# A change to a kernel

A Trainium2 kernel in raw Bass. Each change is traced through the code before it is run; then its result is given, and at the end why.

## The inputs

The reference program's inputs, by name, type and shape:

~~~text
x: float32 [2, 512, 128]
cond_1024: float32 [2, 128]
L0_cond_wi: float32 [128, 128]
L0_cond_ni: float32 [128]
L0_cond_wf: float32 [128, 128]
L0_cond_nf: float32 [128]
L0_cond_wg: float32 [128, 128]
L0_cond_ng: float32 [128]
L0_cond_wo: float32 [128, 128]
L0_cond_no_: float32 [128]
L0_cond_gn: float32 [128]
L0_cond_wm1: float32 [1024, 128]
L0_cond_nm1: float32 [128]
L0_cond_wm2: float32 [128, 512]
L0_cond_nm2: float32 [512]
L0_cond_wa0: float32 [128, 128]
L0_cond_na0: float32 [128]
L0_cond_wa1: float32 [1152, 128]
L0_cond_na1: float32 [128]
L0_cond_wa2: float32 [128, 576]
L0_cond_na2: float32 [576]
L0_cond_wa3: float32 [768, 128]
L0_cond_ba3: float32 [768]
L0_cond_na3: float32 [128]
L0_cond_wr: float32 [768]
L0_cond_wa4: float32 [768, 768]
L0_cond_ba4: float32 [768]
L0_cond_na4: float32 [768]
L1_cond_Wqkv: float32 [128, 384]
L1_cond_Wproj: float32 [128, 128]
L1_cond_bproj: float32 [128]
L1_cond_W1: float32 [128, 512]
L1_cond_b1: float32 [512]
L1_cond_W2: float32 [512, 128]
L1_cond_b2: float32 [128]
L1_cond_g1: float32 [128]
L1_cond_be1: float32 [128]
L1_cond_g2: float32 [128]
L1_cond_be2: float32 [128]
L1_cond_Wada: float32 [128, 768]
L1_cond_bada: float32 [768]
~~~

## The kernel

This version passes the check below. Parts that the changes do not touch are left out, as marked.

~~~python
from contextlib import ExitStack
import numpy as np
import concourse.bass as bass
import concourse.mybir as mybir
FP32 = mybir.dt.float32
BF16 = mybir.dt.bfloat16
ALU = mybir.AluOpType
ACT = mybir.ActivationFunctionType
AX = mybir.AxisListType
P = 128
B = 2
L = 512
D = 128
NT = L // P
H = 16
HD = D // H
MLP = 4 * D
ADA = 576
ADAC = -(-ADA // P)
OUT6 = 6 * D
OC = OUT6 // P
MAGIC = 12582912.0
CLIP = 1e-5
BF16_ONES = 1.0 + 2.0 ** -9 - 2.0 ** -16
BIG = -1e30
def _spans(*items):
    at, out = 0, {}
    for name, width in items:
        out[name] = (at, at + width)
        at += width
    return out, at
# ... lines 32 to 42 stand in the diff
W4_ROUND = (0, 1, 2, 5)
W4_STEPS = (3, 4)
MAIN = ["wi", "wf", "wg", "wo", "wm1", "wm2"]
WCOL = {n: i for i, n in enumerate(["wa0", "wa1", "wa2", "wa3", "wi", "wf", "wg", "wo", "wm1", "wm2", "wa4"])}
WCOUNT = {"wa0": D * D, "wa1": 2 * ADA * D, "wa2": D * ADA, "wa3": OUT6 * D, "wi": D * D, "wf": D * D,
          "wg": D * D, "wo": D * D, "wm1": 2 * MLP * D, "wm2": D * MLP, "wa4": OUT6 * OUT6}
Q_PART = [0, 0, 0, 1, 2, 1]
# ... lines 50 to 52 left out
ROWS = P // 2
# ... lines 54 to 57 left out
HP = 2 * PICKED
# ... lines 59 to 75 left out
ATT_BANKS = (7, 2)
PROJ_BANKS = (4, 3)
XHAT_BANKS = (5, 6)
W1_BANKS = ((7, 4, 5, 0), (2, 3, 0, 2))
W2_BANKS = (1, 4)
E_OLD = {1: 3, 5: 4}
E_NEW = {7: 0, 9: 1, 11: 2}
# ... lines 83 to 97 stand in the diff
def build(nc, x, cond_w, wa4, cond_rows, main_w, l1_w, bcast_rows, cols, rows1, consts, out):
    with ExitStack() as ctx:
        def allocator(stack):
            return lambda name, shape, dt=FP32: stack.enter_context(nc.sbuf_tensor(name, shape, dt))
        ps = ctx.enter_context(nc.psum_tensor("ps", [P, 8 * 512], FP32))
        def bank(i, n=1):
            return ps[:, i * 512:(i + n) * 512]
        sb = allocator(ctx)
        k_f = sb("k_f", [P, KC_N])
        k_b = sb("k_b", [P, KC_N], BF16)
        ones = sb("ones", [P, P])
        unused = sb("unused", [P, 3])
        mhalf = sb("mhalf", [P, 8])
        lw = sb("lw", [P, LW_N])
        ccol = sb("ccol", [P, CC_N])
# ... lines 113 to 152 left out
        junk = mt("junk", [P, 2 * ADA])
        wsum = mt("wsum", [P, 16])
        wmean = mt("wmean", [P, 16])
        whalf = mt("whalf", [P, 2, 16])
        wraw = mt("wraw", [P, 16])
# ... lines 158 to 161 left out
        ct = allocator(cond)
        crow = ct("crow", [B, CR_N])
        cw = ct("cw", [P, CW_N])
        cwq = ct("cwq", [P, CW_N], BF16)
        w4 = ct("w4", [P, OC, OUT6])
        w4q = ct("w4q", [P, OC, OUT6], BF16)
        cu = ct("cu", [B, OUT6])
# ... lines 169 to 174 stand in the diff
        mw = ct("mw", [P, MW_N])
        cond.close()
        mlp = ExitStack()
        lt = allocator(mlp)
        mx = [lt(f"mx{b}", [P, NT, D]) for b in range(B)]
        u3 = [lt(f"u3{b}", [P, 3, NT, D]) for b in range(B)]
        xq3 = [lt(f"xq3{b}", [P, 3, L], BF16) for b in range(B)]
# ... lines 182 to 191 left out
        PT = [sb("PT0", [P, 5, 1024])]
# ... lines 193 to 197 left out
        S = {n: ctx.enter_context(nc.semaphore(n)) for n in SEMAPHORES}
# ... lines 199 to 202 left out
        ident = k_f[:, slice(*KC["ident"])]
# ... lines 204 to 206 left out
        def half_rows(j, n=ROWS):
            first = j // 2 * ROWS
# ... lines 209 to 211 left out
        def tok(t, n=D):
            return slice(t * n, (t + 1) * n)
        def tiles(b):
            return slice(b * NT, (b + 1) * NT)
        def over_tiles(v):
            return v.unsqueeze(1).to_broadcast([P, NT, v.shape[-1]])
        def brow_of(name):
            return brow[:, slice(*BR[name])]
        def crow_of(name, n=None):
            a, z = CR[name]
            return crow[:, a:z if n is None else a + n]
        def par_of(b, i):
            return over_tiles(par[:, b, i * D:(i + 1) * D])
        def cs_of(k, i, j=1):
            return cs[:, k, i:i + j]
        def mean_of(name, p=P):
            return wmean[0:p, WCOL[name]:WCOL[name] + 1]
        def weights(name, c=None):
            a, z = (CW if name in CW else MW)[name]
            n = {"wa2": D, "wm2": D}.get(name, z - a)
# ... lines 232 to 238 stand in the diff
            skip = HP if b == 0 else 0
            for want in wanted:
                queue.wait_ge((S["part0"], S["part1"], S["part2"])[want], 2 * b + i + 1)
                for slot in [s for s, p in enumerate(parts) if p == want]:
                    for half in range(2):
                        first = half * ROWS + slot * HD
                        queue.dma_start(stack[first:first + HD, skip:, :],
# ... lines 246 to 248 left out
        def _(sp):
            sp.dma_start(crow[:, :], cond_rows).then_inc(S["ld_rows"], 16)
            for i, name in enumerate(("wa0", "wa1", "wa2", "wa3")):
                sp.dma_start(cw[:, slice(*CW[name])], cond_w[:, slice(*CW[name])]).then_inc(ld_cw[i], 16)
                if i == 0:
                    sp.dma_start(k_f[:, :], consts).then_inc(S["ld_const"], 16)
                    sp.dma_start(ccol[:, :], cols).then_inc(S["ld_col"], 16)
# ... lines 256 to 262 left out
            sp.dma_start(brow[:, :], bcast_rows.to_broadcast([P, BR_N])).then_inc(S["ld_bcast"], 16)
# ... lines 264 to 282 left out
        def _(pool):
            nc.gpsimd.memset(ones[:, :], 1.0).then_inc(S["consts_set"], 1)
            nc.gpsimd.memset(mhalf[:, :], -0.5).then_inc(S["consts_set"], 1)
            nc.gpsimd.memset(cu[:, :], 0.0).then_inc(S["consts_set"], 1)
            for b in range(B):
                nc.gpsimd.memset(KS[b][:, :, :].bitcast(FP32), BF16_ONES).then_inc(S["stack_init"], 1)
            pool.wait_ge(S["consts_set"], 3)
            def root(r, v):
                return nc.gpsimd.tensor_tensor(r, v, mhalf[0:v.shape[0], 0:v.shape[-1]], ALU.pow)
            def low(dst, src, name):
                c = WCOL[name]
                nc.gpsimd.tensor_scalar(dst, src, whalf[:, 1, c:c + 1], None, ALU.is_lt).then_inc(S["low_ready"], 1)
            def c_root(n, k):
                pool.wait_ge(S["c_mean"], n + 1)
                root(cs_of(k, 2), cs_of(k, 1)).then_inc(S["c_root"], 1)
            c_root(0, 0)
            nc.gpsimd.memset(picks[:, :, :, :, :].bitcast(FP32), 0.0).then_inc(S["picks_init"], 1)
            c_root(1, 1)
            pool.wait_ge(S["half_ready"], 2)
            for name in ("wa2", "wa3"):
                a, z = CW[name]
                low(cwq[:, a:z], cw[:, a:z], name)
            c_root(2, 2)
            c_root(3, 3)
# ... lines 307 to 314 stand in the diff
            for b in range(B):
                pool.wait_ge(S["mx_ready"], b + 1)
                nc.gpsimd.tensor_tensor(u3[b][:, 2, :, :], mx[b][:, :, :], over_tiles(brow_of("ng")), ALU.mult
                                        ).then_inc(S["ug_ready"], 1)
            for stage in range(3):
                if stage == 2:
# ... lines 321 to 323 left out
                for b in range(B):
                    pool.wait_ge(S["m_mean"], B * stage + b + 1)
                    root(rms[b][:, stage, :], vms[b][:, stage, :]).then_inc(S["m_root"], 1)
                if stage == 0:
                    pool.wait_ge(S["mod_copied"], 2)
# ... lines 329 to 340 left out
            for b in range(B):
                pool.wait_ge(S["ln_var"], B + b + 1)
                root(rstd[:, tiles(b)], veps[:, tiles(b)]).then_inc(S["ln_root"], 1)
            for stage in range(3, 5):
# ... lines 345 to 348 left out
                if stage == 4:
                    for t in range(NT):
                        for b in range(B):
                            pool.wait_ge(S["prod_ready"], B * t + b + 1)
                            nc.gpsimd.tensor_tensor(uh[b][:, t, :], prod[b][t % 2][:, :], brow_of("nm2"), ALU.mult
                                                    ).then_inc(S["uh_raw"], 1)
                for b in range(B):
                    pool.wait_ge(S["m_mean"], B * stage + b + 1)
                    root(rms[b][:, stage, :], vms[b][:, stage, :]).then_inc(S["m_root"], 1)
            for b in range(B):
                pool.wait_ge(S["ln_var"], 2 * B + b + 1)
                root(rstd[:, tiles(b)], veps[:, tiles(b)]).then_inc(S["ln_root"], 1)
            pool.wait_ge(S["x2_ready"], B)
            pool.wait_ge(S["ln_root"], 3 * B)
            for b in range(B):
                nc.gpsimd.memset(V1[b][:, :, :, HD:HD + 1], 1.0).then_inc(S["v_ones"], 1)
# ... lines 365 to 368 left out
            for b in range(B):
                nc.gpsimd.tensor_tensor(xs[:, tiles(b), :], xs[:, tiles(b), :], over_tiles(bproj_g[:, b, :]), ALU.add
                                        ).then_inc(S["biased"], 1)
            def split_maxima(n):
# ... lines 373 to 378 left out
                nc.gpsimd.tensor_tensor(left, nm, pt[:, :, :, 0, :], ALU.subtract).then_inc(S["nm_left"], 1)
# ... lines 380 to 386 left out
            for b in range(B):
                pool.wait_ge(S["ln_var"], 3 * B + b + 1)
                root(rstd[:, tiles(b)], veps[:, tiles(b)]).then_inc(S["ln_root"], 1)
                pool.wait_ge(S["xhat_ready"], B + b + 1)
                nc.gpsimd.tensor_tensor(xs[:, tiles(b), :], xs[:, tiles(b), :], over_tiles(b2_g[:, b, :]), ALU.add
                                        ).then_inc(S["biased"], 1)
        @block.scalar
        def _(act):
            def magnitudes(src, name, c=0):
                nc.scalar.activation(junk[:, 0:src.shape[-1]], src, ACT.Abs,
                                     accum_out=wsum[:, WCOL[name] + c:WCOL[name] + c + 1]
                                     ).then_inc(S["wsum_ready"], 1)
            def load_table(fn, i):
                nc.scalar.activation(unused[:, i:i + 1], ones[:, 0:1], fn)
            act.wait_ge(S["consts_set"], 3)
            act.wait_ge(S["ld_rows"], 16)
            nc.scalar.activation(cy[:, 0:D], crow_of("c"), ACT.Silu).then_inc(S["silu_c"], 1)
            act.wait_ge(S["ld_col"], 16)
            nc.scalar.activation(scT[:, :], ccol[:, slice(*CC["cT"])], ACT.Silu).then_inc(S["silu_c"], 1)
            act.wait_ge(S["silu_c"], 1)
            nc.scalar.activation(junk[0:B, 0:D], cy[:, 0:D], ACT.Square, accum_out=cs_of(0, 0)).then_inc(S["c_ssq"], 1)
            for i, name in enumerate(("wa0", "wa1", "wa2", "wa3")):
                act.wait_ge(ld_cw[i], 16)
                act.wait_ge(S["c_ssq"], 1)
                if i:
                    act.wait_ge(S["wsum_ready"], i)
                magnitudes(cw[:, slice(*CW[name])], name)
            act.wait_ge(S["c_row"], 1)
            act.wait_ge(S["wsum_ready"], 4)
            nc.scalar.activation(junk[0:B, 0:D], cy[:, 0:D], ACT.Square, accum_out=cs_of(1, 0)
                                 ).then_inc(S["c_ssq"], 1)
            act.wait_ge(S["c_ssq"], 2)
            for c in range(3):
                act.wait_ge(ld_w4[0], 16)
                act.wait_ge(S["wsum_ready"], 4 + c)
                magnitudes(w4[:, c, :], "wa4", c)
            act.wait_ge(S["c_mm"], 2)
            act.wait_ge(S["c_scale"], 2)
            nc.scalar.activation(cg[:, 0:ADA], bank(1, 3)[0:B, 0:ADA], ACT.Silu, scale=cs_of(1, 7)
                                 ).then_inc(S["c_gate"], 1)
            act.wait_ge(S["c_row"], 2)
            act.wait_ge(S["wsum_ready"], 7)
            nc.scalar.activation(junk[0:B, 0:ADA], cy[:, 0:ADA], ACT.Square, accum_out=cs_of(2, 0)
                                 ).then_inc(S["c_ssq"], 1)
            act.wait_ge(S["c_ssq"], 3)
            for c in range(3, OC):
                act.wait_ge(ld_w4[1], 16)
                act.wait_ge(S["wsum_ready"], 4 + c)
                magnitudes(w4[:, c, :], "wa4", c)
            act.wait_ge(S["c_row"], 3)
            act.wait_ge(S["wsum_ready"], 10)
            nc.scalar.activation(junk[0:B, 0:D], cy[:, 0:D], ACT.Square, accum_out=cs_of(3, 0)
                                 ).then_inc(S["c_ssq"], 1)
            act.wait_ge(S["c_ssq"], 4)
            def round4(c):
                nc.scalar.activation(w4[:, c, :], w4[:, c, :], ACT.Copy, bias=MAGIC, scale=winv[:, 10:11]
                                     ).then_inc(S["w4_magic"], 1)
                act.wait_ge(S["w4_magic"], W4_ROUND.index(c) + 1)
                nc.scalar.activation(w4q[:, c, :], w4[:, c, :], ACT.Copy, bias=-MAGIC).then_inc(S["w4_rounded"], 1)
            act.wait_ge(S["inv_ready"], 1)
            round4(W4_ROUND[0])
            round4(W4_ROUND[1])
            act.wait_ge(S["ld_mainw"], 16)
# ... lines 450 to 465 stand in the diff
            for i in range(4, 6):
                act.wait_ge(S["wsum_ready"], 10 + i)
                magnitudes(mw[:, slice(*MW[MAIN[i]])], MAIN[i])
            for i, name in enumerate(MAIN):
                a, z = MW[name]
                act.wait_ge(S["inv_ready"], 2 if i < 4 else 3)
                nc.scalar.activation(mw[:, a:z], mw[:, a:z], ACT.Copy, bias=MAGIC, scale=winv[:, WCOL[name]:WCOL[name] + 1]
                                     ).then_inc(S["main_magic"], 1)
            for i, name in enumerate(MAIN):
                a, z = MW[name]
                act.wait_ge(S["main_magic"], i + 1)
                nc.scalar.activation(mwq[:, a:z], mw[:, a:z], ACT.Copy, bias=-MAGIC).then_inc(S["main_rounded"], 1)
            act.wait_ge(S["wsum_ready"], 16)
            act.wait_ge(S["gate_pe"], 1)
            nc.scalar.activation(gates[:, :, :, :].rearrange("p i b d -> p (i b d)"), bank(5), ACT.Copy
                                 ).then_inc(S["mod_copied"], 1)
            ssqs = [0]
            def squares(src, b, stage, width=D, ts=range(NT)):
                ring = 4 if width == D else 2
                for t in ts:
# ... lines 486 to 489 left out
                    nc.scalar.activation(junk[:, at:at + width], src(t), ACT.Square,
                                         accum_out=ssq[b][:, stage, t:t + 1]).then_inc(S["m_ssq"], 1)
                    ssqs[0] += 1
            def to_columns(dst, src, n):
                act.wait_ge(S["m_tr"], n + 1)
                nc.scalar.activation(dst, src, ACT.Copy, bias=-MAGIC).then_inc(S["m_xq"], 1)
# ... lines 496 to 506 left out
            for b in range(B):
# ... lines 508 to 515 left out
                act.wait_ge(S["fT_pe"], b + 1)
                nc.scalar.activation(fT[b][:, :], bank(4 * b + 2), ACT.Copy).then_inc(S["fT_ready"], 1)
# ... lines 518 to 520 left out
            for i, parts in enumerate((Q_PART, K_PART)):
                for p in range(3):
                    slots = [s for s, q in enumerate(parts) if q == p]
                    step = slots[1] - slots[0] if len(slots) > 1 else 1
                    for half in range(2):
                        dst = picks[:, i, p, :, half * ROWS:(half + 1) * ROWS].rearrange("c h (s d) -> c h s d", d=HD)
                        src = ident_b[:, half * ROWS:half * ROWS + HP * HD].rearrange("c (d h) -> c h d", h=HP)
# ... lines 528 to 536 left out
            def quantise(b, stage, dst):
                act.wait_ge(S["minv_ready"], B * (stage - 1) + b + 1)
                for t in range(NT // 2, NT):
                    nc.scalar.activation(dst[:, t, :], dst[:, t, :], ACT.Copy, bias=MAGIC,
                                         scale=minv[b][:, 0, t:t + 1]
                                         ).then_inc(S["uh_ready_act" if stage == 4 else "m_q_act"], 1)
# ... lines 543 to 575 left out
            for b in range(B):
                act.wait_ge(S["uhT_pe"], b + 1)
# ... lines 578 to 580 left out
            def modulate_columns(b, i):
                act.wait_ge(S["xhatT_pe"], B * i + b + 1)
                src = bank((1, XHAT_BANKS[b])[i])
                nc.scalar.activation(xmT[b][:, :], src, ACT.Identity, bias=scol[:, i, b:b + 1],
                                     scale=gcol[:, i, b:b + 1]).then_inc(S["xmT_ready"], 1)
            def columns_of_attention(b):
                act.wait_ge(S["atT_pe"], b + 1)
                nc.scalar.activation(xmT[b][:, :], bank(ATT_BANKS[b]), ACT.Copy).then_inc(S["atT_ready"], 1)
# ... lines 589 to 600 left out
            for b in range(B):
# ... lines 602 to 614 left out
                act.wait_ge(S["v_pe"], b + 1)
                nc.scalar.activation(V1[b][:, :, :, 0:HD].rearrange("p t h d -> p (t h) d"),
                                     bank(0).rearrange("p (n d) -> p n d", d=HD), ACT.Copy
                                     ).then_inc(S["v_ready"], 1)
# ... lines 619 to 628 left out
            def copy_values(n):
                act.wait_ge(S["pv_pe"], n + 1)
                if n >= 2:
                    act.wait_ge(S["at_pe"], n - 1)
# ... lines 633 to 659 left out
            def gelu(b):
                for c in range(MLP // P):
                    act.wait_ge(S["w1_pe"], 4 * b + c + 1)
# ... lines 663 to 669 left out
        def _(dve):
            seq = [0]
            def then(ins):
                seq[0] += 1
                ins.then_inc(S["dve_seq"], 1)
                dve.wait_ge(S["dve_seq"], seq[0])
            def later(ins):
                seq[0] += 1
                ins.then_inc(S["dve_seq"], 1)
            def settle():
                dve.wait_ge(S["dve_seq"], seq[0])
            V = nc.vector
            def means(first, n, total, i):
                cols = slice(first, first + n)
                a = KC["count"][0]
                dve.wait_ge(S["wtot_pe"], total)
                if first == 10:
                    then(V.tensor_reduce(wraw[:, cols], bank(7)[:, 10:10 + OC], AX.X, ALU.add))
                src = wraw if first == 10 else bank(4 if first == 4 else 7)
                then(V.tensor_tensor(wraw[:, cols], src[:, cols], k_f[:, a + first:a + first + n], ALU.mult))
                V.tensor_scalar(wmean[:, cols], wraw[:, cols], CLIP, None, ALU.max)
                V.tensor_scalar(whalf[:, 0, cols], wraw[:, cols], CLIP, 0.5, ALU.max, ALU.mult)
                V.tensor_scalar(whalf[:, 1, cols], wraw[:, cols], CLIP, -0.5, ALU.max, ALU.mult
                                ).then_inc(S["half_ready"], 1)
                dve.wait_ge(S["half_ready"], i)
            def high(dst, src, name, lows):
                c = WCOL[name]
                if lows:
                    dve.wait_ge(S["low_ready"], lows)
                then(V.scalar_tensor_tensor(dst, src, whalf[:, 0, c:c + 1], dst, ALU.is_gt, ALU.subtract))
            def ternary(dst, src, name):
                c = WCOL[name]
                then(V.tensor_scalar(dst, src, whalf[:, 1, c:c + 1], None, ALU.is_lt))
                high(dst, src, name, 0)
            def clip4(c):
                dve.wait_ge(S["w4_rounded"], W4_ROUND.index(c) + 1)
                then(V.tensor_scalar(w4q[:, c, :], w4q[:, c, :], -1.0, 1.0, ALU.max, ALU.min))
            def high4(c):
                high(w4q[:, c, :], w4[:, c, :], "wa4", 2 + W4_STEPS.index(c) + 1)
            def ln_stats(ts, eps):
                for t in ts:
                    V.bn_stats(bnst[:, t, :], xs[:, t, :]).then_inc(S["dve_seq"], 1)
                    seq[0] += 1
                dve.wait_ge(S["dve_seq"], seq[0])
                for t in ts:
                    V.bn_aggr(bnmv[:, t, :], bnst[:, t, :]).then_inc(S["dve_seq"], 1)
                    seq[0] += 1
                dve.wait_ge(S["dve_seq"], seq[0])
# ... lines 718 to 732 left out
            def c_mean(k, n, i, eps):
                dve.wait_ge(S["c_ssq"], i)
                V.tensor_scalar(cs_of(k, 1), cs_of(k, 0), 1.0 / n, eps, ALU.mult, ALU.add).then_inc(S["c_mean"], 1)
            def c_quantise(k, i):
                n, chunks, _, w, _, _ = COND[k]
                then(V.tensor_reduce(cs_of(k, 3), cu[:, 0:n], AX.X, ALU.max, apply_absolute_value=True))
                dve.wait_ge(S["c_root"], i)
                then(V.scalar_tensor_tensor(cs_of(k, 4), cs_of(k, 1), CLIP / 127, cs_of(k, 2), ALU.mult, ALU.mult))
                then(V.scalar_tensor_tensor(cs_of(k, 5), cs_of(k, 3), 1.0 / 127, cs_of(k, 4), ALU.mult, ALU.max))
                then(V.reciprocal(cs_of(k, 6), cs_of(k, 5)))
                V.tensor_scalar(cq[:, 0:chunks * P], cu[:, 0:chunks * P], cs_of(k, 6), MAGIC, ALU.mult, ALU.add
                                ).then_inc(S["c_q"], 1)
            def row_done(ins, i):
                ins.then_inc(S["c_row"], 1)
                dve.wait_ge(S["c_row"], i)
            def c_scale(k):
                n, chunks, _, w, _, _ = COND[k]
                V.scalar_tensor_tensor(cs_of(k, 7), cs_of(k, 5), mean_of(w, B), cs_of(k, 2), ALU.mult, ALU.mult
                                       ).then_inc(S["c_scale"], 1)
            def c_columns(k):
                chunks = COND[k][1]
                dve.wait_ge(S["c_tr"], k + 1)
                V.tensor_scalar(cxq[:, 0:chunks, :].rearrange("p c b -> p (c b)"), bank(6)[:, 0:chunks * B],
                                MAGIC, None, ALU.subtract).then_inc(S["c_xq"], 1)
            dve.wait_ge(S["silu_c"], 1)
            dve.wait_ge(S["consts_set"], 3)
            then(V.tensor_tensor(cu[:, 0:D], cy[:, 0:D], crow_of("na0"), ALU.mult))
# ... lines 760 to 762 left out
            V.tensor_copy(k_b[:, :], k_f[:, :]).then_inc(S["masks_ready"], 1)
# ... lines 764 to 768 left out
            dve.wait_ge(S["c_mm"], 1)
            dve.wait_ge(S["c_scale"], 1)
            row_done(V.tensor_scalar(cy[:, 0:D], bank(0)[0:B, 0:D], cs_of(0, 7), None, ALU.mult), 1)
            then(V.tensor_tensor(cu[:, 0:D], cy[:, 0:D], crow_of("na1"), ALU.mult))
# ... lines 773 to 781 left out
            dve.wait_ge(S["c_mm"], 2)
            dve.wait_ge(S["c_gate"], 1)
            row_done(V.scalar_tensor_tensor(cy[:, 0:ADA], bank(1, 3)[0:B, ADA:2 * ADA], cs_of(1, 7),
                                            cg[:, 0:ADA], ALU.mult, ALU.mult), 2)
            then(V.tensor_tensor(cu[:, 0:ADA], cy[:, 0:ADA], crow_of("na2", ADA), ALU.mult))
            c_mean(2, ADA, 3, 1e-8)
            c_quantise(2, 3)
            c_scale(2)
            c_columns(2)
            high(weights("wa3"), cw[:, slice(*CW["wa3"])], "wa3", 2)
            means(10, 1, 3, 3)
            V.reciprocal(winv[:, 10:11], wmean[:, 10:11]).then_inc(S["inv_ready"], 1)
            dve.wait_ge(S["c_mm"], 3)
            dve.wait_ge(S["c_scale"], 3)
            row_done(V.tensor_scalar(cy[:, 0:D], bank(0)[0:B, 0:D], cs_of(2, 7), None, ALU.mult), 3)
            then(V.tensor_tensor(cu[:, 0:D], cy[:, 0:D], crow_of("na3"), ALU.mult))
            c_mean(3, D, 4, 1e-8)
# ... lines 799 to 831 stand in the diff
                dve.wait_ge(S["c_mm"], 5 + b)
                V.scalar_tensor_tensor(par[:, b, :], bank(2 * b, 2)[:, 0:OUT6], dq4[:, b:b + 1], brow_of("ba4"),
                                       ALU.mult, ALU.add).then_inc(S["par_ready"], 1)
                dve.wait_ge(S["par_ready"], b + 1)
            def modulate(b, i):
                then(V.scalar_tensor_tensor(mx[b][:, :, :], par_of(b, i + 1), 1.0, xhat[:, tiles(b), :],
                                            ALU.add, ALU.mult))
                V.tensor_tensor(mx[b][:, :, :], mx[b][:, :, :], par_of(b, i), ALU.add).then_inc(S["mx_ready"], 1)
            def m_mean(b, stage, width=D, eps=1e-8):
                dve.wait_ge(S["m_ssq"], (B * stage + b + 1) * NT if width == D else B * NT * (stage + 1) - (B - 1 - b))
                V.tensor_scalar(vms[b][:, stage, :], ssq[b][:, stage, :], 1.0 / width, eps, ALU.mult, ALU.add
# ... lines 843 to 888 left out
            dve.wait_ge(S["mod_copied"], 2)
            then(V.tensor_tensor(modc[:, :, :], modraw[:, :].rearrange("p (i b) -> p i b", b=B),
                                 ccol[:, slice(*CC["bada"])].unsqueeze(2).to_broadcast([P, 4, B]), ALU.add))
            for i in range(2):
                g = ccol[:, CC["g"][0] + i:CC["g"][0] + i + 1]
                be = ccol[:, CC["be"][0] + i:CC["be"][0] + i + 1]
                V.tensor_scalar(gcol[:, i, :], modc[:, 2 * i + 1, :], 1.0, g, ALU.add, ALU.mult)
                then(V.tensor_scalar(scol[:, i, :], modc[:, 2 * i + 1, :], 1.0, be, ALU.add, ALU.mult))
                V.tensor_tensor(scol[:, i, :], scol[:, i, :], modc[:, 2 * i, :], ALU.add).then_inc(S["mod_ready"], 1)
# ... lines 898 to 903 left out
            for b in range(B):
# ... lines 905 to 907 left out
                V.scalar_tensor_tensor(orow[b][:, :, :], fg[b][:, 1, :, :], 1.0, fg[b][:, 0, :, :],
                                       ALU.subtract, ALU.mult).then_inc(S["ni_ready"], 1)
                dve.wait_ge(S["sig_ready"], 3 * b + 3)
                silu(b, 2)
                V.tensor_tensor(fg[b][:, 2, :, :], fg[b][:, 2, :, :], over_tiles(brow_of("gn")), ALU.mult
                                ).then_inc(S["g_ready"], 1)
            for b in range(B):
                dve.wait_ge(S["fT_ready"], b + 1)
# ... lines 916 to 920 left out
            for b in range(B):
                dve.wait_ge(S["m_root"], B + b + 1)
                dve.wait_ge(S["g_ready"], b + 1)
# ... lines 924 to 976 left out
            for t in range(NT + 1):
                for b in range(B):
                    if t < NT:
                        dve.wait_ge(S["sg_ready"], B * t + b + 1)
                        dve.wait_ge(S["m_dq"], B * 2 + b + 1)
                        if t >= 2:
                            dve.wait_ge(S["m_ssq"], 4 * B * NT + B * (t - 2) + b + 1)
                            dve.wait_ge(S["uh_raw"], B * (t - 2) + b + 1)
# ... lines 985 to 987 left out
                    if t >= 1:
                        dve.wait_ge(S["uh_raw"], B * (t - 1) + b + 1)
                        later(V.tensor_reduce(amax[b][:, 0, t - 1:t], uh[b][:, t - 1, :], AX.X, ALU.max,
                                              apply_absolute_value=True))
# ... lines 992 to 994 left out
            for b in range(B):
                m_steps(b, 4)
                for t in range(NT // 2):
                    V.tensor_scalar(uh[b][:, t, :], uh[b][:, t, :], minv[b][:, 0, t:t + 1], MAGIC,
                                    ALU.mult, ALU.add).then_inc(S["uh_ready"], 1)
                m_scales(b, 4, ["wm2"])
            def gated_copies(b):
                dve.wait_ge(S["uhT_pe"], b + 1)
# ... lines 1003 to 1015 left out
            def split_rest(b):
                for i in range(2):
                    dve.wait_ge(S["part0"], 2 * b + i + 1)
                    V.scalar_tensor_tensor(rest[b][i][:, :], bank(2 + i), QK_SCALE[i], part[b][i][0][:, :],
                                           ALU.mult, ALU.subtract).then_inc(S["rest_ready"], 1)
# ... lines 1021 to 1028 left out
            for low in range(2):
                dve.wait_ge(S["picked_pe"], 2 * low + 2)
                V.tensor_scalar(KS[0][:, slot_head(0, low), :], bank(5 + 2 * low),
                                k_f[:, KC["kone"][0]:KC["kone"][1]], None, ALU.add).then_inc(S["picked_dve"], 1)
            def row_maxima(n, i):
# ... lines 1034 to 1039 left out
                V.tensor_reduce(negmax[n % 2][:, qt, h0:h0 + nh],
                                bank(S_BANKS[k % 3])[:, 0:nh * w].rearrange("p (h w) -> p h w", w=w),
                                AX.X, ALU.max, negate=True).then_inc(S["s_used"], 1)
            def divide(n):
                b, g = divmod(n, NG)
                dve.wait_ge(S["at_pe"], n + 1)
                src = bank(6).rearrange("p (n w) -> p n w", w=32)
                then(V.reciprocal(rden[n % 2][:, :, :], src[:, :, HD:HD + 1]))
                V.tensor_tensor(attn[b][:, :, g * HG * HD:(g + 1) * HG * HD].rearrange("p t (h d) -> p t h d", d=HD),
                                src[:, :, 0:HD].rearrange("p (t h) d -> p t h d", h=HG),
                                rden[n % 2][:, :, :].rearrange("p (t h) d -> p t h d", h=HG)
                                .to_broadcast([P, NT, HG, HD]), ALU.mult).then_inc(S["attn_ready"], 1)
            def add_attention(b):
                dve.wait_ge(S["pr_pe"], b + 1)
                dve.wait_ge(S["biased"], b + 1)
# ... lines 1055 to 1073 left out
            for b in range(B):
                dve.wait_ge(S["w2_pe"], b + 1)
                dve.wait_ge(S["biased"], B + b + 1)
                src = (bank(W2_BANKS[0]).rearrange("p (t d) -> p t d", d=D),
                       bank(W2_BANKS[1], NT).rearrange("p (t d) -> p t d", t=NT)[:, :, 0:D])[b]
                V.tensor_tensor(xs[:, tiles(b), :], xs[:, tiles(b), :], src, ALU.add
                                ).then_inc(S["y_ready"], 1)
        @block.tensor
        def _(pe):
            T = nc.tensor
            def totals(first, n, sums):
                pe.wait_ge(S["wsum_ready"], sums)
                bk = 4 if first == 4 else 7
                T.matmul(bank(bk)[:, first:first + n], ones[:, :], wsum[:, first:first + n], start=True, stop=True
                         ).then_inc(S["wtot_pe"], 1)
            def c_transpose(k):
                pe.wait_ge(S["c_q"], k + 1)
                for c in range(COND[k][1]):
                    ins = T.transpose(bank(6)[:, c * B:(c + 1) * B], cq[:, tok(c)], ident[0:B, 0:B])
                ins.then_inc(S["c_tr"], 1)
            def c_product(k):
                n, chunks, _, w, n_out, bk = COND[k]
                pe.wait_ge(S["c_xq"], k + 1)
                for a in range(0, n_out, 512):
                    z = min(a + 512, n_out)
                    for c in range(chunks):
                        ins = T.matmul(bank(bk + a // 512)[0:B, 0:z - a], cxq[:, c, :], weights(w, c)[:, a:z],
                                       start=(c == 0), stop=(c == chunks - 1))
                ins.then_inc(S["c_mm"], 1)
            pe.wait_ge(S["consts_set"], 3)
            pe.wait_ge(S["ld_const"], 16)
            totals(0, 2, 2)
            c_transpose(0)
            c_product(0)
            totals(2, 2, 4)
            c_transpose(1)
            c_product(1)
# ... lines 1111 to 1139 stand in the diff
                        ins = T.matmul(bank(2 * b + a // 512)[:, 0:z - a], cxq[:, c, b:b + 1].to_broadcast([P, P]),
                                       w4q[:, c, a:z], start=(c == 0), stop=(c == OC - 1))
                ins.then_inc(S["c_mm"], 1)
            a = LW["Wada"][0]
            g0 = R1["bgate"][0]
            for i, j in enumerate((2, 5)):
                for b in range(B):
                    dst = bank(5)[:, (2 * i + b) * D:(2 * i + b + 1) * D]
                    T.matmul(dst, scT[:, b:b + 1].to_broadcast([P, P]), lw[:, a + j * D:a + (j + 1) * D],
                             start=True, stop=False)
                    ins = T.matmul(dst, ones[0:1, :], row1[:, g0 + i * D:g0 + (i + 1) * D], start=False, stop=True)
            ins.then_inc(S["gate_pe"], 1)
            def to_columns(dst, src, done):
                for t in range(NT):
                    ins = T.transpose(dst[:, tok(t)], src(t), ident)
# ... lines 1155 to 1159 left out
            pe.wait_ge(S["mod_copied"], 2)
# ... lines 1161 to 1201 left out
            def gated_columns(b, ts):
                half = NT // 2
                for t in ts:
                    if t < half:
                        pe.wait_ge(S["uh_ready"], half * b + t + 1)
                    else:
                        pe.wait_ge(S["uh_ready_act"], half * b + t - half + 1)
                    for c in range(MLP // P):
                        ins = T.transpose(bank(4 * b + c)[:, tok(t)], uh[b][:, t, tok(c)], ident)
                if ts[-1] == NT - 1:
                    ins.then_inc(S["uhT_pe"], 1)
# ... lines 1213 to 1229 left out
            def project_rows(b):
# ... lines 1231 to 1238 left out
                if b:
                    pe.wait_ge(S["v_ready"], 1)
# ... lines 1241 to 1243 left out
                ins.then_inc(S["v_pe"], 1)
# ... lines 1245 to 1322 left out
            def values(n, kt):
# ... lines 1324 to 1328 left out
                for j in range(HG):
                    s, at = p_at(j, kt)
                    src = PT[n % 2][:, s, at:at + L - kt * P]
# ... lines 1332 to 1338 left out
            def columns_of_attention(b):
                pe.wait_ge(S["attn_ready"], NG * (b + 1))
                to_columns(bank(ATT_BANKS[b]), lambda t: attn[b][:, t, :], S["atT_pe"])
            def projection(b):
                pe.wait_ge(S["gated"], 4 * B)
                pe.wait_ge(S["atT_ready"], b + 1)
# ... lines 1345 to 1351 left out
            def up(b, cs):
                pe.wait_ge(S["xmT_ready"], B + b + 1)
                a = LW["W1"][0]
                for c in cs:
                    T.matmul(bank(W1_BANKS[b][c]), lw[:, a + c * P:a + (c + 1) * P], xmT[b][:, :],
                             start=True, stop=True).then_inc(S["w1_pe"], 1)
# ... lines 1358 to 1397 left out
            ins.then_inc(S["w2_pe"], 1)
# ... lines 1399 to 1405 left out
            ins.then_inc(S["w2_pe"], 1)
def kernel(**inputs):
# ... lines 1408 to 1417 left out
    def rows2(v):
        return _np.broadcast_to(v, (B, v.shape[-1]))
# ... lines 1420 to 1423 left out
    qkv = _np.concatenate([qk, qkv[:, 2][:, heads].reshape(D, D)], 1)
    wproj = a["L1_Wproj"].reshape(H, HD, D)[heads].reshape(D, D)
    sel = _np.zeros((B, B * P), f32)
    for b in range(B):
        sel[b, b * P:(b + 1) * P] = 1.0
    i = _np.arange(P)
    lo, hi = i % (P // 2), P // 2 + i % (P // 2)
    eye = _np.eye(P, dtype=f32)
    mask_q = _np.where(i[None] > i[:, None], f32(BIG), f32(0))
    mask_k = _np.where(i[:, None] > i[None], f32(BIG), f32(0))
    counts = _np.array([1.0 / WCOUNT[name] for name in WCOL] + [0.0] * (16 - len(WCOL)), f32)
    packed = {
        "x": a["x"].reshape(B * NT, P, D).transpose(1, 0, 2).reshape(P, -1),
# ... lines 1437 to 1449 stand in the diff
                                   (i % ROWS >= SROWS).astype(f32)[:, None]], 1),
    }
    nc = _bacc.Bacc("TRN2", target_bir_lowering=False, num_devices=1)
    arrays, args = {}, []
    for name, v in packed.items():
        v = _np.ascontiguousarray(v)
# ... lines 1456 to 1461 left out
    return _np.ascontiguousarray(got.reshape(P, B * NT, D).transpose(1, 0, 2).reshape(B, L, D))
~~~

## The check

Each version is built for the chip and then run in the instruction-level simulator with its race detector on. The run must end, and the outputs must be finite and agree with the reference within bounds. A version can fail by a data race, a semaphore race, a deadlock, NaN or inf, wrong values, a read of memory that it has not written, or a refusal by the build. The simulator fills memory that was never written with NaN and refuses most reads of bytes that still belong to an earlier tile. The race detector takes semaphore waits and drains, with what follows from them, as order. Queue order serves between TensorE's matmuls and transposes, except in the row-tile case below; on another engine it does not order a compute instruction's write after an earlier compute instruction's read, whatever the distance. It also counts as data races, when nothing orders them, two engines on one PSUM bank and 32-partition quadrant, reads included; two matmuls from different row tiles of one tiling mode into one bank and quadrant; and two Pool instructions in which different Q7 cores both read or both write the same 16 partitions, the cores being counted from each operand's start partition. A wait on an engine's compute instruction covers its earlier compute instructions. Most reads of SBUF or PSUM bytes last written under another tensor's name are refused, padding included.

## Change 1, to the kernel above

~~~diff
--- before.py
+++ after.py
@@ -32,11 +32,11 @@
 CW, CW_N = _spans(("wa0", D), ("wa1", 2 * ADA), ("wa2", ADAC * D), ("wa3", OUT6))
 MW, MW_N = _spans(("wi", D), ("wf", D), ("wg", D), ("wo", D), ("wm1", 2 * MLP), ("wm2", MLP))
 LW, LW_N = _spans(("Wada", OUT6), ("Wqkv", 3 * D), ("Wproj", D), ("W1", MLP), ("W2", MLP), ("Wqk0", 2 * D))
-CR, CR_N = _spans(("c", D), ("na0", D), ("na1", D), ("na2", ADAC * P), ("na3", D), ("ba3", OUT6),
-                  ("wr", OUT6), ("na4", OUT6), ("sel", 2 * P))
+CR, CR_N = _spans(("c", D), ("na0", D), ("na1", D), ("na2", ADAC * P), ("na3", D), ("sel", 2 * P))
 BR, BR_N = _spans(("ni", D), ("nf", D), ("ng", D), ("gn", D), ("no", D), ("nm1", D), ("nm2", MLP),
                   ("ba4", OUT6), ("bproj", D), ("b2", D))
-CC, CC_N = _spans(("cT", B), ("g", 2), ("be", 2), ("b1", 4), ("bada", 4))
+CC, CC_N = _spans(("cT", B), ("g", 2), ("be", 2), ("b1", 4), ("bada", 4),
+                  ("ba3", OC), ("wr", OC), ("na4", OC))
 R1, R1_N = _spans(("bgate", 2 * D))
 KC, KC_N = _spans(("ident", P), ("pickLo", P), ("pickHi", P), ("maskQlo", P), ("maskQhi", P // 2),
                   ("maskKlo", P // 2), ("maskKhi", P), ("count", 16), ("kone", 1))
@@ -83,15 +83,15 @@
 PV_AT = {6: (0, 1, 3), 10: (2,)}
 PV_SLOTS = {0: 2, 1: 4, 3: 4, 2: 5}
 SEMAPHORES = [
-    "atT_pe", "atT_ready", "at_pe", "attn_ready", "biased", "c_gate", "c_mean", "c_mm", "c_q", "c_root", "c_row",
-    "c_scale", "c_ssq", "c_tr", "c_xq", "consts_set", "dq4_pe", "dve_seq", "fT_pe", "fT_ready", "g_ready",
+    "atT_pe", "atT_ready", "at_pe", "attn_ready", "biased", "c_gate", "c_mean", "c_sq", "c_sum", "c_mx", "c_mxb", "s3_pe", "c_mm", "c_q", "c_root", "c_row",
+    "c_scale", "c_ssq", "c_tr", "c_xq", "consts_set", "dve_seq", "fT_pe", "fT_ready", "g_ready",
     "gate_pe", "gated", "gelu_ready", "h_ready", "half_ready", "hrow_pe", "inv_ready", "ld_bcast", "ld_col",
     "ld_const", "ld_l1", "ld_mainw", "ld_rows", "ld_x", "ln_bias", "ln_root", "xhat_mid", "ln_var", "low_ready", "m_dq", "m_mean", "m_mm",
     "m_q", "m_q_act", "m_root", "m_ssq", "m_tr", "m_xq", "main_magic", "main_ready", "main_rounded", "masks_ready",
     "minv_ready", "mod_copied", "mod_pe", "mod_ready", "mx_ready", "niT_pe", "ni_ready", "nm_copied", "nm_hi", "nm_left", "nm_mid", "nm_ready", "o_ready",
     "p_ready", "par_ready", "part0", "part1", "part2", "pr_pe", "prod_ready", "pv_pe", "pv_ready", "qk_pe",
     "rest_ready", "picks_init", "picks_ready", "picked_pe", "picked_act", "picked_dve", "s_pe", "s_used", "sg_ready", "sig_ready", "silu_c", "st_pe", "stack_init", "stored", "ug_ready",
-    "uhT_pe", "uh_raw", "uh_ready", "uh_ready_act", "v_ones", "v_pe", "v_ready", "w1_pe", "w2_pe", "w4_magic",
+    "uhT_pe", "uh_raw", "uh_ready", "uh_ready_act", "v_ones", "v_pe", "v_ready", "w1_pe", "w2_pe", "w4_magic", "w4_ready",
     "w4_rounded", "wm1_pe", "wm2_pe", "wsum_ready", "wtot_pe", "x2_ready", "xh_ready", "xh_ready_dve", "xhatT_pe",
     "xhat_ready", "xmT_ready", "y_ready",
 ]
@@ -169,6 +169,11 @@
         cq = ct("cq", [B, OUT6])
         cy = ct("cy", [B, OUT6])
         cg = ct("cg", [B, OUT6])
+        yc = ct("yc", [P, OC, B])
+        gc = ct("gc", [P, OC, B])
+        uc = ct("uc", [P, OC, B])
+        sqc = ct("sqc", [P, 2, OC, B])
+        colv = ct("colv", [P, 12, B])
         cxq = ct("cxq", [P, OC, B], BF16)
         cs = ct("cs", [B, 6, 8])
         dq4 = ct("dq4", [P, B])
@@ -232,7 +237,13 @@
             return (cwq if name in CW else mwq)[:, a + (c or 0) * n:a + (c or 0) * n + n]
         COND = [(D, 1, "na0", "wa0", D, 0), (D, 1, "na1", "wa1", 2 * ADA, 1), (ADA, ADAC, "na2", "wa2", D, 0),
                 (D, 1, "na3", "wa3", OUT6, 1), (OUT6, OC, "na4", "wa4", OUT6, 0)]
-        RMS = 5
+        V3, M_RMS, R_RMS, S_NA, M_NA, R_NA, MX_P, MX, GUARD, STEP, INV, S_RMS = range(12)
+        def colv_of(i):
+            return colv[:, i, :]
+        def over_chunks(v):
+            return v.unsqueeze(1).to_broadcast([P, OC, B])
+        def ccol_of(name):
+            return ccol[:, slice(*CC[name])]
         block = ctx.enter_context(nc.Block())
         def stack_parts(queue, b, i, wanted=range(3)):
             stack, parts, done = ((QS[b], Q_PART, q_stacked[b]), (KS[b], K_PART, k_stacked[b]))[i]
@@ -307,8 +318,9 @@
             pool.wait_ge(S["half_ready"], 3)
             for c in W4_STEPS:
                 low(w4q[:, c, :], w4[:, c, :], "wa4")
-            c_root(4, RMS)
-            c_root(5, 4)
+            for n, mean, r in ((4, M_RMS, R_RMS), (5, M_NA, R_NA)):
+                pool.wait_ge(S["c_mean"], n + 1)
+                root(colv_of(r), colv_of(mean)).then_inc(S["c_root"], 1)
             for b in range(B):
                 pool.wait_ge(S["ln_var"], b + 1)
                 root(rstd[:, tiles(b)], veps[:, tiles(b)]).then_inc(S["ln_root"], 1)
@@ -450,16 +462,7 @@
             for i, name in enumerate(MAIN[:4]):
                 act.wait_ge(S["wsum_ready"], 10 + i)
                 magnitudes(mw[:, slice(*MW[name])], name)
-            act.wait_ge(S["c_row"], 4)
-            act.wait_ge(S["wsum_ready"], 14)
-            nc.scalar.activation(junk[0:B, 0:OUT6], cy[:, :], ACT.Square, accum_out=cs_of(RMS, 0)
-                                 ).then_inc(S["c_ssq"], 1)
             round4(W4_ROUND[2])
-            act.wait_ge(S["c_row"], 5)
-            act.wait_ge(S["c_ssq"], 5)
-            nc.scalar.activation(junk[0:B, 0:OUT6], cg[:, :], ACT.Square, accum_out=cs_of(4, 0)
-                                 ).then_inc(S["c_ssq"], 1)
-            act.wait_ge(S["c_ssq"], 6)
             round4(W4_ROUND[3])
             act.wait_ge(S["mod_pe"], 1)
             nc.scalar.activation(modraw[:, :], bank(4)[:, 16:16 + 4 * B], ACT.Copy).then_inc(S["mod_copied"], 1)
@@ -799,33 +802,52 @@
             c_quantise(3, 4)
             c_scale(3)
             c_columns(3)
+            def column_mean(i, total, mean, eps):
+                dve.wait_ge(S["c_sum"], i + 1)
+                then(V.tensor_reduce(colv_of(total), bank(6)[:, 32 + 16 * i:32 + 16 * i + OC * B]
+                                     .rearrange("p (c b) -> p b c", b=B), AX.X, ALU.add))
+                V.tensor_scalar(colv_of(mean), colv_of(total), 1.0 / OUT6, eps, ALU.mult, ALU.add
+                                ).then_inc(S["c_mean"], 1)
+            dve.wait_ge(S["s3_pe"], 1)
+            then(V.tensor_copy(colv_of(V3), bank(0)[:, 256:256 + B]))
+            dve.wait_ge(S["c_mm"], 4)
+            for b in range(B):
+                ins = V.scalar_tensor_tensor(yc[:, :, b], bank(1)[:, 0:OC * B].rearrange("p (c b) -> p c b", b=B)[:, :, b],
+                                             colv[:, V3, b:b + 1], ccol_of("ba3"), ALU.mult, ALU.add)
+            then(ins)
+            V.tensor_tensor(sqc[:, 0, :, :], yc[:, :, :], yc[:, :, :], ALU.mult).then_inc(S["c_sq"], 1)
+            clip4(0)
+            clip4(1)
+            column_mean(0, S_RMS, M_RMS, 1e-6)
             high4(3)
-            dve.wait_ge(S["c_mm"], 4)
-            dve.wait_ge(S["c_scale"], 4)
-            V.scalar_tensor_tensor(cy[:, :], bank(1, 2)[0:B, 0:OUT6], cs_of(3, 7), crow_of("ba3"),
-                                   ALU.mult, ALU.add).then_inc(S["c_row"], 1)
-            clip4(0)
-            c_mean(RMS, OUT6, 5, 1e-6)
-            clip4(1)
+            dve.wait_ge(S["c_root"], 5)
+            then(V.tensor_tensor(gc[:, :, :], yc[:, :, :], over_chunks(colv_of(R_RMS)), ALU.mult))
+            then(V.tensor_tensor(gc[:, :, :], gc[:, :, :], ccol_of("wr").unsqueeze(2).to_broadcast([P, OC, B]), ALU.mult))
+            V.tensor_tensor(sqc[:, 1, :, :], gc[:, :, :], gc[:, :, :], ALU.mult).then_inc(S["c_sq"], 1)
+            then(V.tensor_tensor(uc[:, :, :], gc[:, :, :], ccol_of("na4").unsqueeze(2).to_broadcast([P, OC, B]), ALU.mult))
+            V.tensor_reduce(colv_of(MX_P), uc[:, :, :].rearrange("p c b -> p b c"), AX.X, ALU.max,
+                            apply_absolute_value=True).then_inc(S["c_mx"], 1)
+            column_mean(1, S_NA, M_NA, 1e-8)
+            dve.wait_ge(S["c_mxb"], 1)
+            later(V.tensor_reduce(colv_of(MX), bank(6)[:, 128:128 + B * P].rearrange("p (b n) -> p b n", b=B), AX.X, ALU.max))
             means(4, 4, 4, 4)
             V.reciprocal(winv[:, 4:8], wmean[:, 4:8]).then_inc(S["inv_ready"], 1)
+            dve.wait_ge(S["c_root"], 6)
+            settle()
+            then(V.scalar_tensor_tensor(colv_of(GUARD), colv_of(M_NA), CLIP / 127, colv_of(R_NA), ALU.mult, ALU.mult))
+            then(V.scalar_tensor_tensor(colv_of(STEP), colv_of(MX), 1.0 / 127, colv_of(GUARD), ALU.mult, ALU.max))
+            then(V.reciprocal(colv_of(INV), colv_of(STEP)))
+            then(V.tensor_tensor(uc[:, :, :], uc[:, :, :], over_chunks(colv_of(INV)), ALU.mult))
+            then(V.tensor_scalar(uc[:, :, :], uc[:, :, :], MAGIC, None, ALU.add))
+            V.tensor_scalar(cxq[:, :, :], uc[:, :, :], MAGIC, None, ALU.subtract).then_inc(S["c_xq"], 1)
             high4(4)
-            dve.wait_ge(S["c_root"], 5)
-            V.scalar_tensor_tensor(cg[:, :], cy[:, :], cs_of(RMS, 2), crow_of("wr"), ALU.mult, ALU.mult
-                                   ).then_inc(S["c_row"], 1)
-            dve.wait_ge(S["c_row"], 5)
-            then(V.tensor_tensor(cu[:, :], cg[:, :], crow_of("na4"), ALU.mult))
-            c_mean(4, OUT6, 6, 1e-8)
-            c_quantise(4, 6)
-            c_scale(4)
             clip4(2)
             clip4(5)
-            c_columns(4)
+            V.tensor_scalar(unused[:, 2:3], k_f[:, 0:1], 0.0, None, ALU.mult).then_inc(S["w4_ready"], 1)
+            then(V.scalar_tensor_tensor(dq4[:, :], colv_of(STEP), mean_of("wa4"), colv_of(R_NA), ALU.mult, ALU.mult))
             means(8, 2, 5, 5)
             V.reciprocal(winv[:, 8:10], wmean[:, 8:10]).then_inc(S["inv_ready"], 1)
             ln_stats(list(range(NT, B * NT)), 1e-6)
-            dve.wait_ge(S["dq4_pe"], 1)
-            then(V.tensor_copy(dq4[:, :], bank(4)[:, 0:B]))
             ln_apply(list(range(NT)), 1)
             dve.wait_ge(S["ld_bcast"], 16)
             def parameters(b):
@@ -1111,29 +1133,42 @@
             c_transpose(2)
             c_product(2)
             totals(10, OC, 10)
-            c_transpose(3)
-            c_product(3)
-            totals(4, 4, 14)
             pe.wait_ge(S["ld_l1"], 32)
             pe.wait_ge(S["silu_c"], 2)
-            pe.wait_ge(S["half_ready"], 4)
             a = LW["Wada"][0]
             for i, j in enumerate((0, 1, 3, 4)):
                 ins = T.matmul(bank(4)[:, 16 + B * i:16 + B * (i + 1)], lw[:, a + j * D:a + (j + 1) * D], scT[:, :],
                                start=True, stop=True)
             ins.then_inc(S["mod_pe"], 1)
-            c_transpose(4)
-            pe.wait_ge(S["c_scale"], 5)
-            pe.wait_ge(S["c_q"], 5)
-            pe.wait_ge(S["mod_copied"], 1)
+            c_transpose(3)
+            pe.wait_ge(S["c_scale"], 4)
             a = CR["sel"][0]
             for b in range(B):
-                ins = T.matmul(bank(4)[:, b:b + 1], crow[:, a + b * P:a + (b + 1) * P], cs_of(4, 7),
+                ins = T.matmul(bank(0)[:, 256 + b:256 + b + 1], crow[:, a + b * P:a + (b + 1) * P], cs_of(3, 7),
                                start=True, stop=True)
-            ins.then_inc(S["dq4_pe"], 1)
-            totals(8, 2, 16)
+            ins.then_inc(S["s3_pe"], 1)
+            pe.wait_ge(S["c_xq"], 4)
+            for c in range(OC):
+                ins = T.matmul(bank(1)[:, c * B:(c + 1) * B], weights("wa3")[:, tok(c)], cxq[:, 0, :],
+                               start=True, stop=True)
+            ins.then_inc(S["c_mm"], 1)
+            def column_sum(i):
+                pe.wait_ge(S["c_sq"], i + 1)
+                T.matmul(bank(6)[:, 32 + 16 * i:32 + 16 * i + OC * B], ones[:, :],
+                         sqc[:, i, :, :].rearrange("p c b -> p (c b)"), start=True, stop=True).then_inc(S["c_sum"], 1)
+            column_sum(0)
+            totals(4, 4, 14)
+            column_sum(1)
+            pe.wait_ge(S["c_mx"], 1)
+            for b in range(B):
+                ins = T.matmul(bank(6)[:, 128 + b * P:128 + (b + 1) * P], colv[:, MX_P, b:b + 1].to_broadcast([P, P]),
+                               ident, start=True, stop=True)
+            ins.then_inc(S["c_mxb"], 1)
             pe.wait_ge(S["c_xq"], 5)
-            for b in range(B):
+            pe.wait_ge(S["w4_ready"], 1)
+            for b in range(B):
+                if b:
+                    totals(8, 2, 16)
                 for a in range(0, OUT6, 512):
                     z = min(a + 512, OUT6)
                     for c in range(OC):
@@ -1437,13 +1472,14 @@
         "cond_w": _np.concatenate([a["wa0"].T, a["wa1"].T, chunks(pad(a["wa2"].T, ADAC * P)), a["wa3"].T], 1),
         "wa4": chunks(a["wa4"].T),
         "cond_rows": _np.concatenate([a["cond_1024"], rows2(a["na0"]), rows2(a["na1"]), rows2(pad(a["na2"], ADAC * P)),
-                                      rows2(a["na3"]), rows2(a["ba3"]), rows2(a["wr"]), rows2(a["na4"]), sel], 1),
+                                      rows2(a["na3"]), sel], 1),
         "main_w": _np.concatenate([a["wi"].T, a["wf"].T, a["wg"].T, a["wo"].T, a["wm1"].T, chunks(a["wm2"].T)], 1),
         "l1_w": _np.concatenate([a["L1_Wada"], qkv, wproj, a["L1_W1"], chunks(a["L1_W2"]), qk0], 1),
         "bcast_rows": _np.concatenate([a["ni"], a["nf"], a["ng"], a["gn"], a["no_"], a["nm1"], a["nm2"], a["ba4"],
                                        a["L1_bproj"], a["L1_b2"]])[None],
         "cols": _np.concatenate([a["cond_1024"].T, _np.stack([a["L1_g1"], a["L1_g2"], a["L1_be1"], a["L1_be2"]], 1),
-                                 a["L1_b1"].reshape(-1, P).T, a["L1_bada"].reshape(OC, P).T[:, [0, 1, 3, 4]]], 1),
+                                 a["L1_b1"].reshape(-1, P).T, a["L1_bada"].reshape(OC, P).T[:, [0, 1, 3, 4]],
+                                 a["ba3"].reshape(OC, P).T, a["wr"].reshape(OC, P).T, a["na4"].reshape(OC, P).T], 1),
         "rows1": _np.concatenate([a["L1_bada"][2 * D:3 * D], a["L1_bada"][5 * D:]])[None],
         "consts": _np.concatenate([eye, eye[lo], eye[hi], mask_q[lo], mask_q[hi][:, P // 2:], mask_k[lo][:, :P // 2],
                                    mask_k[hi], _np.broadcast_to(counts, (P, 16)),
~~~

### Trace

1. Hunks in order.
 - Spans: CR loses ba3, wr and na4; CC gains them, OC=6 columns each.
 - Semaphores: adds c_sq, c_sum, c_mx, c_mxb, s3_pe and w4_ready; drops dq4_pe.
 - Tiles: yc, gc, uc, sqc and colv [P,12,B], small and in SBUF.
 - Names: RMS=5 is replaced by colv indices 0..11, with helpers.
 - Pool: roots 5 and 6 now act on colv.
 - ACT: both Square reductions on cy and cg go, with waits c_row 4, c_row 5, wsum_ready 14, c_ssq 5 and c_ssq 6.
 - DVE: layer 3 output, RMS, na4 and quantisation move to column form, reading banks 0, 1 and 6. A write to `unused[:, 2:3]` signals w4_ready.
 - PE: the Wada products on bank 4 move ahead of `c_transpose(3)` and `totals(4, 4, 14)`. The waits half_ready 4 and mod_copied 1 go. New matmuls write bank 0[256:258], bank 1[0:12], bank 6[32:44], bank 6[48:60] and bank 6[128:384].
 - Host: packs "cond_rows" and "cols" to match.

2. Packing. CC order is cT, g, be, b1, bada, ba3, wr, na4. The host concatenates cond_1024.T, the four g/be columns, b1, bada, ba3, wr, na4, in the same order. `reshape(OC, P).T` puts feature c*128+p at [p,c]. wa3 chunk `tok(c)` as stationary gives output partition p = feature c*128+p. The layouts agree.

3. Does DVE read ccol before it lands? ACT waits `ld_col` 16 before its second Silu and the first c_ssq increment. DVE's c_mean waits on c_ssq cover that, so ccol is ordered before the yc instruction.

4. Operand legality of the new matmuls.
 - wa3 is bf16 [128,128] against cxq bf16 [128,2].
 - column_sum is fp32 `ones` against 12 fp32 columns.
 - The sel product is crow [2,128] against cs_of(3,7) [2,1].
 - The maximum broadcast is colv `to_broadcast([P, P])` against ident, with out[m,n] = sum over k of colv[k]*ident[k,n] = colv[n]. That places every partition's maximum on each row.
 Each output fits one 512-column bank: 128+256=384. Each DVE instruction has at most one PSUM tensor input. The Pool root uses SBUF only, with mhalf[0:128,0:2] inside [P,8]. None of these is refused on the printed rules.

5. Bank 0. PE writes [256:258] after `c_transpose(3)`, which waits c_q 4. DVE's row 3 read of bank 0 carries c_row 3, waited on before c_q 4 is raised. PE is therefore behind that read. DVE reads the new columns after s3_pe 1. PE's next bank 0 write is the final product, behind c_xq 5, which DVE raises after `then(V.tensor_copy(colv_of(V3)...))`. Ordered.

6. Bank 1. The earlier reader is ACT (c_gate), before c_q 4: DVE's row 2 waits c_gate. DVE reads the new 12 columns after c_mm 4. The final product for b=0 writes banks 0 and 1 behind c_xq 5, later than the settled yc. Ordered.

7. Bank 6, first sum. `column_sum(0)` follows PE's wait c_xq 4, whose increment sits on DVE's bank 6 read in `c_columns(3)`. DVE reads [32:44] after c_sum 1. `column_sum(1)` waits c_sq 2, which DVE raises after the settled reduce of sum 0. That pair is ordered.

8. Bank 6, maximum broadcast. Does PE hold off its [128:384] write while DVE reads [48:60]? DVE's order is c_sq 2, then uc, then `V.tensor_reduce(colv_of(MX_P)...).then_inc(S["c_mx"], 1)`, and only then `column_mean(1, S_NA, M_NA, 1e-8)`. That last call waits c_sum 2 and reads bank(6)[:,48:60]. PE runs `column_sum(1)`, which raises c_sum 2, then `pe.wait_ge(S["c_mx"], 1)`, then two matmuls into bank(6). c_mx was raised before DVE's read, so it says nothing about that read. No other wait stands between column_sum(1) and these matmuls. DVE waits c_mxb only after column_mean(1), too late to order the matmuls behind or ahead of its read. Once c_sum is 2 and c_mx is 1, both engines may be in bank 6, in all four quadrants. The columns differ, but the Trainium skill's PSUM page says a collision goes by bank × quadrant, disjoint columns included. This is an unordered pair on every schedule.

9. Bank 4, the moved Wada block. PE writes [16:24] and raises mod_pe 1, and later `totals(4, 4, 14)` writes [4:8] of the same bank.
 - ACT runs magnitudes up to wsum_ready 14, `round4(W4_ROUND[2])`, `round4(W4_ROUND[3])`, waits mod_pe 1, then copies bank(4)[16:24].
 - PE's totals waits wsum_ready 14 alone, which precedes ACT's copy.
 - `column_sum(0)` in front waits on c_sq from DVE, whose latest ACT condition there is nothing past round4(1).
 So PE's write and ACT's read of bank 4 are unordered. The old order had half_ready 4 before Wada and mod_copied 1 before the next bank 4 write. DVE's `means(4, 4, 4, 4)` also reads bank 4[4:8] after wtot_pe 4, with no wait on mod_copied. Against ACT's read, that is a second unordered pair.

10. Counts. wtot_pe: (0,2)=1, (2,2)=2, (10)=3, (4,4)=4, (8,2)=5, matching DVE's totals 4 and 5. c_mean: four row means, then 5 and 6; Pool waits n+1 = 5, 6 and c_root reaches 5, 6. c_mm: the column product is 4, and the final products are 5 and 6. c_xq: columns 0..3, then 5. The half_ready order 3, 4, 5 holds.

11. Deadlock? PE reaches column_sum(0) without needing anything later from DVE. DVE needs w4_rounded 2, which ACT raises before main magnitudes. high4(3) needs Pool's low, behind half_ready 3. `totals(8, 2, 16)` sits between the b=0 and b=1 products and waits only on ACT magnitudes, which depend on mod_pe, already raised. No cycle shows. The lines queueing the l1 load are left out.

12. `unused[:, 2:3]`. The calls of load_table are left out, so overlap with ACT's dummy writes stays undecided. The finding does not need it.

13. Weighing. Values and shapes look right, and the build has no visible objection. Two bank conflicts lack any ordering: bank 4 between PE or DVE and ACT's modraw copy, and bank 6 between PE's maximum broadcast and DVE's sum read. Both follow from printed waits and hold on every schedule. The bank 6 pair is also close in time. The race detector is expected to report a data race on a PSUM bank.

Verdict before the run: it fails with a data race (chance of passing: 4 in 100).

### Result

The version failed with a data race.

~~~text
PsumBankConflict: PSUM bank conflict (core 0): Activation READ(ps) and the earlier PE WRITE(ps) both use PSUM bank 4, partitions 0-31, and nothing orders them: the earlier instruction is PE instruction #34 and engine Activation is only synchronized with PE instructions through #23.
Prior Instruction I-1839 :  PE Matmult wait:S[wsum_ready]>=14 out=[dt.float32@ps_set+2052:[[4096, 128], [1, 4]]] in=[dt.float32@wsum_set+4:[[16, 128], [1, 4]], dt.float32@ones_set:[[128, 128], [1, 128]]] start_tensor_calc=True stop_tensor_calc=True tile_size=(128, 128) tile_position=(0, 0)  update:S[wtot_pe]++1
Current Instruction I-410 : ACT Activation wait:S[mod_pe]>=1 out=[dt.float32@modraw_set:[[8, 128], [1, 8]]] in=[dt.float32@ps_set+2064:[[4096, 128], [1, 8]], 0, 1, 0] func=ActivationFunctionType.Copy  update:S[mod_copied]++1
~~~

## Trying a fix

Step 9 found this: PE instruction #34 (`totals(4, 4, 14)`, I-1839) writes bank 4 while Activation's modraw copy (I-410) knows PE only through #23. PE must wait for `mod_copied` 1. Step 8's bank 6 slip needs PE to wait for `c_mean` 6.

~~~diff
--- before.py
+++ after.py
@@ -1158,7 +1158,9 @@
                          sqc[:, i, :, :].rearrange("p c b -> p (c b)"), start=True, stop=True).then_inc(S["c_sum"], 1)
             column_sum(0)
+            pe.wait_ge(S["mod_copied"], 1)
             totals(4, 4, 14)
             column_sum(1)
             pe.wait_ge(S["c_mx"], 1)
+            pe.wait_ge(S["c_mean"], 6)
             for b in range(B):
                 ins = T.matmul(bank(6)[:, 128 + b * P:128 + (b + 1) * P], colv[:, MX_P, b:b + 1].to_broadcast([P, P]),
~~~

PE writes bank 4 only after the copy, and `wtot_pe` 4 carries that order to DVE. `c_mean` 6 sits behind DVE's settled read of bank 6. Neither wait closes a cycle: `mod_pe` and `c_sum` 2 are raised earlier, and the next `mod_copied` increment waits for `gate_pe`. The shifted addresses of the tiles overlaid after `cond.close()` rest partly on left-out lines and could hide another fault, but a pass is likely. Chance of passing: 83 in 100.

The patched version passed the check.

The run confirms both waits together in the simulator's check; the patched version was not run on a chip. The bank 6 wait was not tested alone. "PE must wait" and "needs PE to wait" are too strong: moving the later write of each pair to a different, free bank would also do. This is a cure. It gives up the overlap of `totals(4, 4, 14)` and the PE work behind it with ACT's last two `round4` calls and copy. `c_mean` 6 makes the `c_mx` wait redundant.

## Why change 1 failed

The deciding rule, in the check's text and the Trainium skill's PSUM page, goes by bank and 32-partition quadrant, disjoint columns included. In the passing kernel totals preceded the Wada products, so `mod_pe` covered it. `half_ready` 4 put DVE's bank 4 read before Wada, and `mod_copied` 1 held the next bank 4 write.

A chip does not arbitrate: if the accesses overlap it raises `PSUM_COLLISION` and reads can return wrong data. Whether they overlap in time there was not run.

The trace in hindsight. The forecast of a data race was right, and step 9 decided it: its first pair is the one reported. Its second pair, DVE's read against ACT's copy, is likewise unordered in the code, though no message names it; the patched version orders both with one wait. Step 8's bank 6 pair also follows from the printed waits, but no run showed it alone. Step 11 left the l1 load open; the pass settles it for the simulator only. Step 12 could have been closed: ACT's left-out lines come after its wait for `gate_pe` 1, which PE raises after waiting for `w4_ready` 1, so `load_table` calls there follow DVE's write to `unused`.

To carry over. When matmul groups that share a PSUM bank are reordered on TensorE, recheck that every two accesses by different engines to one bank and 32-partition quadrant, two reads included, are still ordered, whatever the columns.
